# A change to a kernel

A Trainium2 kernel in raw Bass. Each change is traced through the code before it is run; then its result is given, and at the end why.

## The inputs

From the reference program:

~~~python
kernel_name = 'mk_adaln_d1_jaxref_r8_52db2d'
~~~

The reference program's inputs, by name, type and shape:

~~~text
L0_attn_x: float32 [8, 1024, 128]
L0_attn_Wq: float32 [128, 128]
L0_attn_Wk: float32 [128, 128]
L0_attn_Wv: float32 [128, 128]
L0_attn_Wbeta: float32 [128, 16]
L0_attn_b_beta: float32 [16]
L0_attn_Wo: float32 [128, 128]
L0_attn_b_o: float32 [128]
L0_attn_ln_g: float32 [128]
L0_attn_ln_b: float32 [128]
L0_ffn_ln_gamma: float32 [128]
L0_ffn_ln_beta: float32 [128]
L0_ffn_gate_w: float32 [8, 128]
L0_ffn_w1: float32 [8, 256, 128]
L0_ffn_w2: float32 [8, 128, 256]
L0_c: float32 [8, 128]
L0_wmod: float32 [128, 768]
~~~

## The kernel

This version passes the check below. Parts that the changes do not touch are left out, as marked.

~~~python
from contextlib import ExitStack
import concourse.bass as bass
from concourse import mybir
F32 = mybir.dt.float32
F32R = mybir.dt.float32r
U32 = mybir.dt.uint32
ALU = mybir.AluOpType
ACT = mybir.ActivationFunctionType
AX_X = mybir.AxisListType.X
P = 128
TILES = 4
TOK = TILES * P
# ... lines 13 to 19 stand in the diff
    def __add__(self, n):
        return Group(self.b, self.k + n)
    def __sub__(self, n):
        return Group(self.b, self.k - n)
    @property
    def slot(self):
        return self.k % 2
    @property
    def number(self):
        return 2 * self.b + self.k
    @property
    def batch(self):
        return self.b + self.k // 2
def exists(group):
    return not isinstance(group.b, int) or group.number >= 0
def nth(group, per, n):
# ... lines 36 to 42 stand in the diff
    HEADS = wbeta.shape[1]
    D = P // HEADS
    E = gateT.shape[1]
    assert GROUPS == 2 * BATCHES and E == 8
    with ExitStack() as ctx:
        def sb(name, shape, dt=F32):
            return ctx.enter_context(nc.sbuf_tensor(name, shape, dt))
        def psum(name, shape):
            return ctx.enter_context(nc.psum_tensor(name, shape, F32))
        def sem(name):
            return ctx.enter_context(nc.semaphore(name))
        up_ps = psum("up_ps", [P, 3, TOK])
        down_ps = psum("down_ps", [P, 2, TOK])
        ps0 = psum("ps0", [P, TOK])
        ps1 = psum("ps1", [P, TOK])
# ... lines 58 to 63 stand in the diff
        w1_lo = sb("w1_lo", [P, E * 256], F32R)
        w2 = sb("w2", [P, E, 2, P])
        w2_hi = sb("w2_hi", [P, E, 2, P], F32R)
        w2_lo = sb("w2_lo", [P, E, 2, P], F32R)
# ... lines 68 to 70 left out
        Q, K, V, BETA, OUT = range(5)
# ... lines 72 to 75 left out
        cols = sb("cols", [P, 6])
        half_b_beta = sb("half_b_beta", [P, 1])
# ... lines 78 to 85 stand in the diff
        c_sb = sb("c_sb", [P, BATCHES])
        c_tanh = sb("c_tanh", [P, BATCHES])
        c_sig = sb("c_sig", [P, BATCHES])
        silu_c = sb("silu_c", [P, BATCHES])
        mods = sb("mods", [P, 6, BATCHES])
        sign = sb("sign", [P, 2, BATCHES])
        size = sb("size", [P, 2, BATCHES])
        gates = sb("gates", [P, 2, BATCHES])
        row_cols = sb("row_cols", [P, BATCHES, 4])
        scale_h = sb("scale_h", [P, BATCHES])
        rows = sb("rows", [P, BATCHES, 4, P])
# ... lines 97 to 106 left out
        h_hi = sb("h_hi", [P, TOK], F32R)
        h_lo = sb("h_lo", [P, TOK], F32R)
# ... lines 109 to 119 left out
        lnz_mv = sb("lnz_mv", [P, TILES, 2])
        lnz_ve = sb("lnz_ve", [P, TILES])
        lnz_r = sb("lnz_r", [P, TILES])
        nz_tm = sb("nz_tm", [P, TOK])
# ... lines 124 to 131 left out
        h2_tm = sb("h2_tm", [P, TOK])
        ln3_bn = sb("ln3_bn", [P, TILES, 6])
# ... lines 134 to 139 stand in the diff
        top_ids = sb("top_ids", [P, TILES, 8], U32)
        below = sb("below", [P, TILES, E])
# ... lines 142 to 151 left out
        comb_tm = sb("comb_tm", [P, E, TILES])
        comb_em = sb("comb_em", [E * TILES, P])
        comb_row = sb("comb_row", [1, E * TOK])
        h2_hi = sb("h2_hi", [P, 2, TOK], F32R)
        h2_lo = sb("h2_lo", [P, 2, TOK], F32R)
# ... lines 157 to 164 left out
        s_weights = {n: sem("loaded_" + n) for n in
                     ("c", "wmod", "wq", "wk", "wv", "wbeta", "wo", "cols", "gate", "w1", "w2")}
        x_loaded = [sem("x_loaded0"), sem("x_loaded1")]
        row_loaded = sem("row_loaded")
        stored = [sem("stored0"), sem("stored1")]
        ident_zero = sem("ident_zero")
        consts = sem("consts")
# ... lines 172 to 174 left out
        mods_ps_done = sem("mods_ps_done")
        mod_cols_done = sem("mod_cols_done")
        half_b_beta_done = sem("half_b_beta_done")
        attn_split = sem("attn_split")
        row_cols_done = sem("row_cols_done")
        gates_done = sem("gates_done")
        gate_gamma_done = sem("gate_gamma_done")
        gate_ps_done = sem("gate_ps_done")
        gate_split = sem("gate_split")
        rows_ps_done = sem("rows_ps_done")
        rows_done = sem("rows_done")
        w1_hi_done = sem("w1_hi_done")
        w2_hi_done = sem("w2_hi_done")
        w1_split = sem("w1_split")
        w2_split = sem("w2_split")
# ... lines 190 to 198 left out
        h_hi_done = sem("h_hi_done")
        h_lo_done = sem("h_lo_done")
        beta_ps_done = sem("beta_ps_done")
        v_ps_done = sem("v_ps_done")
        k_ps_done = sem("k_ps_done")
        q_ps_done = sem("q_ps_done")
        beta_tanh_done = sem("beta_tanh_done")
        vsum_done = sem("vsum_done")
# ... lines 207 to 219 left out
        lnz_r_done = sem("lnz_r_done")
        nz_done = sem("nz_done")
# ... lines 222 to 231 left out
        ln3_mv_done = sem("ln3_mv_done")
# ... lines 233 to 238 stand in the diff
        below_done = sem("below_done")
# ... lines 240 to 250 left out
        comb_done = sem("comb_done")
        comb_turned = sem("comb_turned")
        comb_em_done = sem("comb_em_done")
        comb_spread = sem("comb_spread")
# ... lines 255 to 284 left out
        def tile(t):
            return slice(t * P, (t + 1) * P)
        def tiles_of(rows):
            return lambda t: rows[:, tile(t)]
# ... lines 289 to 296 left out
        def first_of_all(g):
            return isinstance(g.b, int) and g.number == 0
# ... lines 299 to 312 left out
        def x2_of(g, first=0, width=TOK):
            start = (g.batch % 2) * (2 * TOK) + (g.slot * TOK + first)
            return x2_tm[:, start:start + width] if isinstance(start, int) else x2_tm[:, bass.ds(start, width)]
        def settle(engine):
# ... lines 317 to 323 stand in the diff
        def _(sp):
            def load_x(g):
                if exists(g - 2):
                    sp.wait_ge(n1_done, nth(g - 2, 1, 1))
                    settle(sp)
                    sp.wait_ge(xb_done, nth(g - 2, 1, 1))
                settle(sp)
                sp.dma_start(x_tm[:, g.slot, :], x[g.number]).then_inc(x_loaded[g.slot], 16)
            sp.dma_start(c_sb[:], cT).then_inc(s_weights["c"], 16)
            load_x(Group(0, 0))
            sp.dma_start(wmod_sb[:], wmod).then_inc(s_weights["wmod"], 16)
            sp.dma_start(wbeta_sb[:], wbeta).then_inc(s_weights["wbeta"], 16)
            sp.dma_start(wv_sb[:], wv).then_inc(s_weights["wv"], 16)
            sp.dma_start(attn_w[:, K, :], wk).then_inc(s_weights["wk"], 16)
            sp.dma_start(wq_sb[:], wq).then_inc(s_weights["wq"], 16)
            sp.dma_start(attn_w[:, OUT, :], wo).then_inc(s_weights["wo"], 16)
            load_x(Group(0, 1))
            sp.dma_start(w1[:], w1T).then_inc(s_weights["w1"], 16)
            sp.dma_start(w2[:], w2T).then_inc(s_weights["w2"], 16)
# ... lines 343 to 353 stand in the diff
                    store(experts - 1)
            def store(g):
                sp.wait_ge(out_done, nth(g, 1, 1))
                settle(sp)
                sp.dma_start(out[g.number], out_tm[:, g.slot, :]).then_inc(stored[g.slot], 16)
            run(sp, slot)
            store(Group(BATCHES - 1, 1))
            for p in range(2):
                sp.wait_ge(stored[p], 16 * BATCHES)
        @block.gpsimd
        def _(pool):
            nc.gpsimd.memset(ident[:], 0.0).then_inc(ident_zero, 1)
            pool.wait_ge(ident_zero, 1)
            nc.gpsimd.affine_select(out=ident[:], in_=ident[:], compare_op=ALU.not_equal, fill=1.0, base=0,
                                    pattern=[[-1, P]], channel_multiplier=1).then_inc(consts, 1)
            nc.gpsimd.memset(minus_half[:], -0.5).then_inc(consts, 1)
            nc.gpsimd.iota(expert_ids[:], pattern=[[0, TILES], [1, E]], base=0, channel_multiplier=0,
                           allow_small_or_imprecise_dtypes=True).then_inc(consts, 1)
            nc.gpsimd.memset(mean_w[:], 1.0 / P).then_inc(consts, 1)
            pool.wait_ge(consts, 4)
# ... lines 374 to 405 left out
            def slot(s, experts, late, early):
# ... lines 407 to 413 left out
                if early and s == 1:
                    pool.wait_ge(h_hi_done, nth(early, 1, 1))
                    if exists(early - 1):
                        pool.wait_ge(q_ps_done, nth(early - 1, 1, 1))
                    nc.gpsimd.tensor_tensor(h_lo[:], h_cm[:], h_hi[:].bitcast(F32), ALU.subtract)\
                        .then_inc(h_lo_done, 1)
                if experts:
                    if s == 0:
                        spread(experts, 0)
                    elif s == 1:
                        spread(experts, 1)
                        spread(experts, 2)
                    elif s < 7:
                        spread(experts, s + 1)
                    if s >= 2:
                        add_expert(experts, s - 1)
# ... lines 430 to 437 stand in the diff
                        settle(pool)
                        nc.gpsimd.tensor_tensor(by_tile(xb_tm[:, early.slot, :]), by_tile(x_tm[:, early.slot, :]),
                                                row_of(SHIFT_A, early, TILES), ALU.add).then_inc(xb_done, 1)
                    if s == 6 and has_next(early):
                        ln1_scales(early + 1)
            ln1_scales(Group(0, 0))
            run(pool, slot)
# ... lines 445 to 455 stand in the diff
                act.wait_ge(ln1_nmr_done, nth(g, 1, 1))
                if exists(g - 1):
                    act.wait_ge(n1_turned, nth(g - 1, 1, 1))
                for t in range(TILES):
                    ins = nc.scalar.activation(n1_tm[:, tile(t)], x_tm[:, g.slot, tile(t)], ACT.Identity,
                                               scale=ln1_r[:, t:t + 1], bias=ln1_nmr[:, t:t + 1])
                ins.then_inc(n1_done, 1)
            def gelu(g, e):
                for f in range(2):
# ... lines 465 to 474 left out
                    nc.scalar.activation(gelu_cm[:, e % 2, f, :], up_ps[:, UP_BANK[c], :], ACT.Gelu)\
                        .then_inc(gelu_done, 1)
            def gate_sum(g):
                act.wait_ge(sum_done, nth(g, E - 1, E - 1))
                if exists(g - 1):
                    act.wait_ge(gated_turned, nth(g - 1, 1, 1))
# ... lines 481 to 487 stand in the diff
                        if n:
                            act.wait_ge(squared, nth(late, EXP_SQUARINGS, n))
# ... lines 490 to 495 stand in the diff
                    gelu(late, 0)
                if early and s == 7 and has_next(early):
                    first_norm(early + 1)
                if s == 5 and experts and exists(experts - 1):
                    gate_sum(experts - 1)
                if early:
                    if s == 0:
                        act.wait_ge(n1_turned, nth(early, 1, 1))
                        if first_of_all(early):
                            act.wait_ge(mod_cols_done, 1)
# ... lines 506 to 508 left out
                        nc.scalar.activation(h_cm[:], ps1[:], ACT.Identity, scale=batch_col(scale_h[:], early),
                                             bias=batch_col(mods[:, 0, :], early)).then_inc(h_done, 1)
                        act.wait_ge(h_done, nth(early, 1, 1))
# ... lines 512 to 517 stand in the diff
                            act.wait_ge(half_b_beta_done, 1)
                        if exists(early - 1):
                            act.wait_ge(beta_done, nth(early - 1, 1, 1))
                        nc.scalar.activation(beta_tanh[:], ps1[:], ACT.Tanh, scale=0.5, bias=half_b_beta[:])\
                            .then_inc(beta_tanh_done, 1)
                        act.wait_ge(v_ps_done, nth(early, 1, 1))
                        if exists(early - 1):
# ... lines 525 to 544 stand in the diff
                        if exists(late - 2):
                            act.wait_ge(up_done, nth(late - 2, CHUNKS, CHUNKS))
                        nc.scalar.activation(h2_hi[:, late.slot, :], ps2[:], ACT.Copy).then_inc(h2_hi_done, 1)
                    if s == 6:
                        act.wait_ge(below_done, nth(late, 1, 1))
                        if exists(late - 1):
# ... lines 551 to 561 stand in the diff
        @block.vector
        def _(dve):
            done = [0]
            def then(ins):
                done[0] += 1
                ins.then_inc(setup_step, 1)
                dve.wait_ge(setup_step, done[0])
            def first_stats(g):
                dve.wait_ge(x_loaded[g.slot], turn(g))
                stats(g, tiles_of(x_tm[:, g.slot, :]), ln1_bn, ln1_bn_done, ln1_mv, ln1_mv_done, ln1_nmr_done)
            def stats(g, src, bn, bn_done, mv, mv_done, mv_used):
                settle(dve)
                for t in range(TILES):
                    ins = nc.vector.bn_stats(bn[:, t, :], src(t))
                ins.then_inc(bn_done, 1)
                dve.wait_ge(bn_done, nth(g, 1, 1))
                if exists(g - 1):
                    dve.wait_ge(mv_used, nth(g - 1, 1, 1))
                settle(dve)
# ... lines 581 to 591 stand in the diff
            def repeated(row):
                return row.rearrange("p (h o) -> p h o", o=1).broadcast_to([P, HEADS, D])
            dve.wait_ge(s_weights["wbeta"], 16)
            nc.vector.tensor_copy(by_head(attn_w[:, BETA, :]), repeated(wbeta_sb[:]))
# ... lines 596 to 603 stand in the diff
            then(nc.vector.tensor_copy(by_head(attn_w[:, Q, :]), repeated(head_sums[:, 1, :])))
            dve.wait_ge(s_weights["wk"], 16)
            dve.wait_ge(s_weights["wo"], 16)
# ... lines 607 to 613 stand in the diff
            nc.vector.scalar_tensor_tensor(out=gates[:], in0=size[:], scalar=GATE_FLOOR, in1=sign[:],
                                           op0=ALU.max, op1=ALU.mult).then_inc(gates_done, 1)
            nc.vector.tensor_scalar(row_cols[:, :, SCALE_B], mods[:, 4, :], 1.0, None, ALU.add)
            nc.vector.tensor_copy(row_cols[:, :, SHIFT_B], mods[:, 3, :])
            dve.wait_ge(gates_done, 1)
            nc.vector.tensor_scalar(row_cols[:, :, SCALE_A], gates[:, 0, :], cols[:, 4:5], None, ALU.mult)
            nc.vector.tensor_scalar(row_cols[:, :, SHIFT_A], gates[:, 0, :], cols[:, 5:6], None, ALU.mult)\
                .then_inc(row_cols_done, 1)
            dve.wait_ge(s_weights["gate"], 16)
            nc.vector.tensor_scalar(gate_gamma[:], gate[:], cols[:, 2:3], None, ALU.mult).then_inc(gate_gamma_done, 1)
            dve.wait_ge(consts, 4)
            def normalize(dst, src, mv, r, n_done):
                for t in range(TILES):
                    ins = nc.vector.tensor_scalar(dst[:, tile(t)], src(t), mv[:, t, 0:1], r[:, t:t + 1],
                                                  ALU.subtract, ALU.mult)
                ins.then_inc(n_done, 1)
            def scale_expert(g, e):
                dve.wait_ge(down_done, nth(g, E, e + 1))
                dve.wait_ge(comb_spread, nth(g, E, e + 1))
# ... lines 633 to 655 left out
            def early_work(s, early):
                if s == 4:
# ... lines 658 to 662 left out
                    dve.wait_ge(k_ps_done, nth(early, 1, 1))
                    dve.wait_ge(vsum_done, nth(early, 1, 1))
                    nc.vector.tensor_tensor(kv_cm[:], ps1[:], vsum_cm[:], ALU.mult).then_inc(kv_done, 1)
# ... lines 666 to 670 left out
                    nc.vector.tensor_tensor_scan(state_cm[:, early.slot, :], beta_cm[:], kv_cm[:], start,
                                                 ALU.mult, ALU.add).then_inc(scan_done, 1)
                    dve.wait_ge(scan_done, nth(early, 1, 1))
                    dve.wait_ge(q_ps_done, nth(early, 1, 1))
                    if exists(early - 1):
                        dve.wait_ge(o_lo_done, nth(early - 1, 1, 1))
                    nc.vector.tensor_tensor(o_cm[:], ps0[:], state_cm[:, early.slot, :], ALU.mult)\
                        .then_inc(o_done, 1)
                if s == 5:
# ... lines 680 to 698 stand in the diff
                        dve.wait_ge(z_turned, nth(early - 1, 1, 1))
                    nc.vector.scalar_tensor_tensor(out=z_cm[:], in0=ps1[:], scalar=cols[:, 1:2], in1=h_cm[:],
                                                   op0=ALU.add, op1=ALU.add).then_inc(z_done, 1)
            def late_work(s, late):
                if s == 0:
# ... lines 704 to 713 stand in the diff
                    dve.wait_ge(nza_done, nth(late, 1, 1))
                    dve.wait_ge(xb_done, nth(late, 1, 1))
                    nc.vector.tensor_tensor(x2_of(late), nza_tm[:], xb_tm[:, late.slot, :], ALU.add)\
# ... lines 717 to 720 left out
                if s == 3:
# ... lines 722 to 729 left out
                    nc.vector.tensor_tensor(by_tile(h2_tm[:]), by_tile(n2c_tm[:]), row_of(SHIFT_B, late, TILES),
                                            ALU.add).then_inc(h2_done, 1)
                    dve.wait_ge(h2_done, nth(late, 1, 1))
                    stats(late, tiles_of(h2_tm), ln3_bn, ln3_bn_done, ln3_mv, ln3_mv_done, ln3_ve_done)
# ... lines 734 to 740 stand in the diff
                    nc.vector.tensor_tensor(logits[:], scaled_logits[:],
                                            gate_bias[:].rearrange("p (o e) -> p o e", o=1)
                                            .broadcast_to([P, TILES, E]), ALU.add).then_inc(logits_done, 1)
                    dve.wait_ge(logits_done, nth(late, 1, 1))
                    settle(dve)
                    for t in range(TILES):
                        ins = nc.vector.max(top[:, t, :], logits[:, t, :])
                    ins.then_inc(top_done, 1)
                    dve.wait_ge(top_done, nth(late, 1, 1))
                    nc.vector.tensor_tensor(below[:], logits[:], top[:, :, 0:1].broadcast_to([P, TILES, E]),
                                            ALU.subtract).then_inc(below_done, 1)
                    for t in range(TILES):
                        ins = nc.vector.max_index(top_ids[:, t, :], top[:, t, :], logits[:, t, :])
                    ins.then_inc(top_ids_done, 1)
# ... lines 755 to 760 left out
                    nc.vector.tensor_scalar(exp_den[:], exp_tanh[:], -1.0, 1.0, ALU.mult, ALU.add).then_inc(den_done, 1)
# ... lines 762 to 768 left out
                    nc.vector.scalar_tensor_tensor(out=powers[:, 0], in0=exp_tanh[:], scalar=1.0, in1=exp_rec[:],
                                                   op0=ALU.add, op1=ALU.mult).then_inc(root_done, 1)
                if s == 7:
# ... lines 772 to 781 left out
                    if exists(late - 1):
                        dve.wait_ge(comb_turned, nth(late - 1, 1, 1))
                    nc.vector.tensor_tensor(comb_tm[:].rearrange("p e t -> p t e"), exp_chosen[:],
                                            exp_sum_rec[:].rearrange("p (t o) -> p t o", o=1)
                                            .broadcast_to([P, TILES, E]), ALU.mult).then_inc(comb_done, 1)
            def slot(s, experts, late, early):
                if s == 5 and late:
# ... lines 789 to 794 stand in the diff
                    elif exists(experts - 1):
                        scale_expert(experts - 1, E - 1)
                if early and s == 6 and has_next(early):
                    first_stats(early + 1)
# ... lines 799 to 808 left out
            run(dve, slot)
            scale_expert(Group(BATCHES - 1, 1), E - 1)
            add_residual(Group(BATCHES - 1, 1))
        @block.tensor
        def _(pe):
# ... lines 814 to 822 stand in the diff
                return nc.tensor.matmul(dst, w_hi, x_lo, start=False, stop=True)
            def turn_tiles(dst, src):
                for t in range(TILES):
                    ins = nc.tensor.transpose(dst[:, tile(t)], src[:, tile(t)], ident[:])
                return ins
            def project(dst, which, x_hi, x_lo):
                return product(dst, attn_hi[:, which, :], attn_lo[:, which, :], x_hi[:], x_lo[:])
            def up(g, e):
                if e == 0:
                    pe.wait_ge(h2_hi_done, nth(g, 1, 1))
                    pe.wait_ge(h2_lo_done, nth(g, 1, 1))
                for f in range(2):
                    c = 2 * e + f
                    before, back = chunk_before(c)
                    if exists(g - back):
                        pe.wait_ge(gelu_done, nth(g - back, CHUNKS, before + 1))
                    w = slice(c * P, (c + 1) * P)
                    product(up_ps[:, UP_BANK[c], :], w1_hi[:, w], w1_lo[:, w],
                            h2_hi[:, g.slot, :], h2_lo[:, g.slot, :]).then_inc(up_done, 1)
            def down(g, e):
# ... lines 843 to 847 left out
                if e in SPLIT:
# ... lines 849 to 853 left out
                    for f in range(2):
                        ins = nc.tensor.matmul(dst, w2_hi[:, e, f, :], gelu_lo[:, e % 2, f, :], start=False,
                                               stop=f == 1)
                else:
                    for f in range(2):
                        pe.wait_ge(gelu_done, nth(g, CHUNKS, 2 * e + f + 1))
                        ins = nc.tensor.matmul(dst, w2[:, e, f, :], gelu_cm[:, e % 2, f, :], start=f == 0, stop=f == 1)
                ins.then_inc(down_done, 1)
# ... lines 862 to 888 stand in the diff
                    up(late, 0)
                if s == 0 and late:
                    pe.wait_ge(z_done, nth(late, 1, 1))
                    turn_tiles(ps0, z_cm).then_inc(z_turned, 1)
                if s == 0 and early:
                    pe.wait_ge(n1_done, nth(early, 1, 1))
# ... lines 895 to 921 stand in the diff
                        pe.wait_ge(comb_em_done, nth(late - 1, 1, 1))
                    else:
                        pe.wait_ge(gate_split, 1)
                    turn_tiles(ps2, h2_tm).then_inc(h2_turned, 1)
                if s == 6:
# ... lines 927 to 930 left out
                    if early:
# ... lines 932 to 934 left out
                        project(ps1[:], OUT, o_hi, o_lo).then_inc(out_ps_done, 1)
# ... lines 936 to 946 stand in the diff
    import numpy as np
# ... lines 948 to 950 left out
    def a(name):
        return np.asarray(inputs["L0_" + name])
    x = a("attn_x")
    B, S, C = x.shape
    groups = B * S // TOK
    E, F, _ = a("ffn_w1").shape
    arrays = {
        "x": x.reshape(groups, TILES, P, C).transpose(0, 2, 1, 3).reshape(groups, P, TOK),
# ... lines 959 to 967 stand in the diff
    }
    arrays = {n: np.ascontiguousarray(v) for n, v in arrays.items()}
# ... lines 970 to 977 left out
~~~

## The check

Each version is built for the chip and then run in the instruction-level simulator with its race detector on. The run must end, and the outputs must be finite and agree with the reference within bounds. A version can fail by a data race, a semaphore race, a deadlock, NaN or inf, wrong values, a read of memory that it has not written, or a refusal by the build. The simulator fills memory that was never written with NaN and refuses most reads of bytes that still belong to an earlier tile.

## Change 1, to the kernel above

~~~diff
--- before.py
+++ after.py
@@ -13,7 +13,7 @@
 EPS = 1e-5
 GATE_FLOOR = 0.25
 EXP_SQUARINGS = 2
-SPLIT = (0, 1, 7)
+SPLIT = (0, 1, 3)
 class Group:
     def __init__(self, b, k):
         self.b, self.k = b, k
@@ -36,7 +36,7 @@
     return (2 * per) * group.b + (per * group.k + n)
 def turn(group, by=16):
     return by * group.b + by * (group.k // 2 + 1)
-def adaln_moe_kernel(nc, x, cT, wmod, wq, wk, wv, wbeta, b_beta, wo, b_o, ln_g, ln_b, gamma, beta_, gateT,
+def adaln_moe_kernel(nc, x, cT, wmod, wq, wk, wv, wbeta, b_beta, wo, vectors, gateT,
                      w1T, w2T, out):
     GROUPS = x.shape[0]
     BATCHES = cT.shape[1]
@@ -58,6 +58,7 @@
         ps2 = psum("ps2", [P, TOK])
         ident = sb("ident", [P, P])
         minus_half = sb("minus_half", [P, TILES])
+        table_warm = sb("table_warm", [P, TILES])
         expert_ids = sb("expert_ids", [P, TILES, E])
         w1 = sb("w1", [P, E * 256])
         w1_hi = sb("w1_hi", [P, E * 256], F32R)
@@ -78,8 +79,7 @@
         gate = sb("gate", [P, E])
         gate_gamma = sb("gate_gamma", [P, E])
         gate_mid = sb("gate_mid", [P, E])
-        gate_hi = sb("gate_hi", [P, E], F32R)
-        gate_lo = sb("gate_lo", [P, E], F32R)
+        gate_split_w = sb("gate_split_w", [P, 2, E], F32R)
         gate_bias = sb("gate_bias", [P, E])
         mean_w = sb("mean_w", [P, P])
         wmod_sb = sb("wmod_sb", [P, 6 * P])
@@ -134,6 +134,7 @@
         ln3_mv = sb("ln3_mv", [P, TILES, 2])
         ln3_ve = sb("ln3_ve", [P, TILES])
         ln3_r = sb("ln3_r", [P, TILES])
+        raw_logits = sb("raw_logits", [P, TILES, E])
         scaled_logits = sb("scaled_logits", [P, TILES, E])
         logits = sb("logits", [P, TILES, E])
         top = sb("top", [P, TILES, 8])
@@ -233,6 +234,7 @@
         ln3_ve_done = sem("ln3_ve_done")
         ln3_r_done = sem("ln3_r_done")
         logits_ps_done = sem("logits_ps_done")
+        logits_read = sem("logits_read")
         logits_scaled = sem("logits_scaled")
         logits_done = sem("logits_done")
         top_done = sem("top_done")
@@ -317,7 +319,8 @@
             engine.nop(nofuse=True)
         def by_tile(rows):
             return rows.rearrange("p (t c) -> p t c", t=TILES)
-        ROW_BANKS = [down_ps[:, 0, :], down_ps[:, 1, :], ps2[:]]
+        def row_bank(b):
+            return down_ps[:, b % 2, :]
         def gb_of(g):
             return batch_col(gates[:, 1, :], g)
         @block.sync
@@ -343,11 +346,11 @@
             def slot(s, experts, late, early):
                 if s == 1 and early and has_next(early) and not first_of_all(early):
                     load_x(early + 1)
-                if s == 7 and late:
-                    sp.wait_ge(comb_em_done, nth(late, 1, 1))
+                if s == 0 and experts:
+                    sp.wait_ge(comb_em_done, nth(experts, 1, 1))
                     settle(sp)
-                    if exists(late - 1):
-                        sp.wait_ge(comb_spread, nth(late - 1, E, E))
+                    if exists(experts - 1):
+                        sp.wait_ge(comb_spread, nth(experts - 1, E, E))
                         settle(sp)
                     sp.dma_start(comb_row[0:1, :], comb_em[:]).then_inc(row_loaded, 16)
                 if s == 7 and experts and exists(experts - 1):
@@ -430,8 +433,10 @@
                 if late and s == 4:
                     rstd(late, ln3_mv, ln3_mv_done, ln3_ve, ln3_ve_done, ln3_r, ln3_r_done, logits_scaled)
                 if early:
-                    if s == 5:
+                    if s == (7 if first_of_all(early) else 5):
                         if first_of_all(early):
+                            pool.wait_ge(rows_done, 1)
+                        elif first_of_all(early - 2):
                             pool.wait_ge(rows_done, BATCHES)
                         if exists(early - 2):
                             pool.wait_ge(x2_done, nth(early - 2, 1, 1))
@@ -445,11 +450,12 @@
             add_expert(Group(BATCHES - 1, 1), E - 1)
         @block.scalar
         def _(act):
-            for n, row in enumerate((b_o, gamma, beta_, ln_g, ln_b)):
-                act.dma_start(cols[:, n + 1:n + 2], row.rearrange("(c o) -> c o", o=1)).then_inc(s_weights["cols"], 16)
+            act.dma_start(cols[:, 1:6], vectors).then_inc(s_weights["cols"], 16)
             act.dma_start(cols[:, 0:1], b_beta.rearrange("(h o) -> h o", o=1).broadcast_to([HEADS, D]))\
                 .then_inc(s_weights["cols"], 16)
             act.dma_start(gate[:], gateT).then_inc(s_weights["gate"], 16)
+            act.wait_ge(consts, 4)
+            nc.scalar.activation(table_warm[:], minus_half[:], ACT.Gelu)
             act.wait_ge(s_weights["c"], 16)
             nc.scalar.activation(c_tanh[:], c_sb[:], ACT.Tanh, scale=0.5).then_inc(silu_tanh_done, 1)
             def first_norm(g):
@@ -481,7 +487,13 @@
                 settle(act)
                 nc.scalar.activation(gated_cm[:], sum_cm[:, g.slot, :], ACT.Copy, scale=gb_of(g))\
                     .then_inc(gated_done, 1)
+            def copy_rows(b):
+                act.wait_ge(rows_ps_done, b + 1)
+                nc.scalar.activation(rows[:, b].rearrange("p w c -> p (w c)"), row_bank(b), ACT.Copy)\
+                    .then_inc(rows_done, 1)
             def slot(s, experts, late, early):
+                if late and first_of_all(late) and s < BATCHES - 1:
+                    copy_rows(s + 1)
                 if s == 7 and late:
                     act.wait_ge(root_done, nth(late, 1, 1))
                     for n in range(EXP_SQUARINGS):
@@ -490,6 +502,11 @@
                         elif exists(late - 1):
                             act.wait_ge(exp_sum_done, nth(late - 1, 1, 1))
                         nc.scalar.activation(powers[:, n + 1], powers[:, n], ACT.Square).then_inc(squared, 1)
+                if experts and s == 0:
+                    act.wait_ge(comb_turned, nth(experts, 1, 1))
+                    if exists(experts - 1):
+                        act.wait_ge(row_loaded, nth(experts - 1, 16, 16))
+                    nc.scalar.activation(comb_em[:], ps2[0:E * TILES, 0:P], ACT.Copy).then_inc(comb_em_done, 1)
                 if experts and s < 7:
                     gelu(experts, s + 1)
                 if s == 7 and late:
@@ -512,6 +529,9 @@
                         if exists(early - 1):
                             act.wait_ge(q_ps_done, nth(early - 1, 1, 1))
                         nc.scalar.activation(h_hi[:], h_cm[:], ACT.Copy).then_inc(h_hi_done, 1)
+                        if first_of_all(early):
+                            act.wait_ge(s_weights["w1"], 16)
+                            nc.scalar.activation(w1_hi[:], w1[:], ACT.Copy).then_inc(w1_hi_done, 1)
                     if s == 2:
                         act.wait_ge(beta_ps_done, nth(early, 1, 1))
                         if first_of_all(early):
@@ -525,20 +545,15 @@
                             act.wait_ge(kv_done, nth(early - 1, 1, 1))
                         nc.scalar.activation(vsum_cm[:], ps0[:], ACT.Copy).then_inc(vsum_done, 1)
                         if first_of_all(early):
-                            for b in range(BATCHES):
-                                act.wait_ge(rows_ps_done, b + 1)
-                                nc.scalar.activation(rows[:, b].rearrange("p w c -> p (w c)"), ROW_BANKS[b % 3],
-                                                     ACT.Copy).then_inc(rows_done, 1)
+                            act.wait_ge(s_weights["w2"], 16)
+                            nc.scalar.activation(w2_hi[:], w2[:], ACT.Copy).then_inc(w2_hi_done, 1)
                     if s == 5:
                         act.wait_ge(o_done, nth(early, 1, 1))
                         if exists(early - 1):
                             act.wait_ge(out_ps_done, nth(early - 1, 1, 1))
                         nc.scalar.activation(o_hi[:], o_cm[:], ACT.Copy).then_inc(o_hi_done, 1)
                         if first_of_all(early):
-                            act.wait_ge(s_weights["w1"], 16)
-                            nc.scalar.activation(w1_hi[:], w1[:], ACT.Copy).then_inc(w1_hi_done, 1)
-                            act.wait_ge(s_weights["w2"], 16)
-                            nc.scalar.activation(w2_hi[:], w2[:], ACT.Copy).then_inc(w2_hi_done, 1)
+                            copy_rows(0)
                 if late:
                     if s == 4:
                         act.wait_ge(h2_turned, nth(late, 1, 1))
@@ -551,11 +566,6 @@
                             act.wait_ge(root_done, nth(late - 1, 1, 1))
                         nc.scalar.activation(exp_tanh[:], below[:], ACT.Tanh, scale=0.5 / 2 ** EXP_SQUARINGS)\
                             .then_inc(exp_tanh_done, 1)
-                    if s == 7:
-                        act.wait_ge(comb_turned, nth(late, 1, 1))
-                        if exists(late - 1):
-                            act.wait_ge(row_loaded, nth(late - 1, 16, 16))
-                        nc.scalar.activation(comb_em[:], ps2[0:E * TILES, 0:P], ACT.Copy).then_inc(comb_em_done, 1)
             first_norm(Group(0, 0))
             run(act, slot)
             gate_sum(Group(BATCHES - 1, 1))
@@ -581,11 +591,11 @@
                 for t in range(TILES):
                     ins = nc.vector.bn_aggr(mv[:, t, :], bn[:, t, :])
                 ins.then_inc(mv_done, 1)
+            first_stats(Group(0, 0))
             dve.wait_ge(silu_tanh_done, 1)
             then(nc.vector.tensor_scalar(c_sig[:], c_tanh[:], 0.5, 0.5, ALU.mult, ALU.add))
             nc.vector.tensor_tensor(silu_c[:], c_sb[:], c_sig[:], ALU.mult).then_inc(silu_done, 1)
-            first_stats(Group(0, 0))
-            dve.wait_ge(s_weights["cols"], 96)
+            dve.wait_ge(s_weights["cols"], 32)
             nc.vector.tensor_scalar(half_b_beta[:], cols[:, 0:1], 0.5, None, ALU.mult).then_inc(half_b_beta_done, 1)
             def by_head(row):
                 return row.rearrange("p (h d) -> p h d", h=HEADS)
@@ -596,8 +606,9 @@
             dve.wait_ge(s_weights["wv"], 16)
             nc.vector.tensor_reduce(head_sums[:, 0, :], by_head(wv_sb[:]), AX_X, ALU.add)
             dve.wait_ge(mods_ps_done, 1)
-            then(nc.vector.tensor_copy(mods[:].rearrange("p j b -> p (j b)"), ps0[:, 0:6 * BATCHES]))
-            nc.vector.tensor_scalar(scale_h[:], mods[:, 1, :], 1.0, None, ALU.add).then_inc(mod_cols_done, 1)
+            nc.vector.tensor_copy(mods[:, 0, :], ps0[:, 0:BATCHES])
+            nc.vector.tensor_scalar(scale_h[:], ps0[:, BATCHES:2 * BATCHES], 1.0, None, ALU.add)\
+                .then_inc(mod_cols_done, 1)
             dve.wait_ge(s_weights["wq"], 16)
             then(nc.vector.tensor_reduce(head_sums[:, 1, :], by_head(wq_sb[:]), AX_X, ALU.add))
             nc.vector.tensor_copy(by_head(attn_w[:, V, :]), repeated(head_sums[:, 0, :]))
@@ -607,7 +618,9 @@
             then(nc.vector.tensor_copy(attn_hi[:], attn_w[:]))
             nc.vector.tensor_tensor(attn_lo[:], attn_w[:], attn_hi[:].bitcast(F32), ALU.subtract)\
                 .then_inc(attn_split, 1)
-            gagb = mods[:].rearrange("p (h j) b -> p h j b", j=3)[:, :, 2, :]
+            dve.wait_ge(mods_ps_done, 2)
+            then(nc.vector.tensor_copy(mods[:, 2:].rearrange("p j b -> p (j b)"), ps2[:, 2 * BATCHES:6 * BATCHES]))
+            gagb = mods[:, 2:6:3, :]
             then(nc.vector.tensor_scalar(sign[:], gagb, 0.0, 2.0, ALU.is_ge, ALU.mult))
             then(nc.vector.tensor_scalar(sign[:], sign[:], -1.0, None, ALU.add))
             then(nc.vector.tensor_tensor(size[:], gagb, sign[:], ALU.mult))
@@ -680,19 +693,21 @@
                     dve.wait_ge(o_hi_done, nth(early, 1, 1))
                     nc.vector.tensor_tensor(o_lo[:], o_cm[:], o_hi[:].bitcast(F32), ALU.subtract)\
                         .then_inc(o_lo_done, 1)
-                    if first_of_all(early):
-                        dve.wait_ge(w1_hi_done, 1)
-                        nc.vector.tensor_tensor(w1_lo[:], w1[:], w1_hi[:].bitcast(F32), ALU.subtract)\
-                            .then_inc(w1_split, 1)
-                        dve.wait_ge(w2_hi_done, 1)
-                        nc.vector.tensor_tensor(w2_lo[:], w2[:], w2_hi[:].bitcast(F32), ALU.subtract)\
-                            .then_inc(w2_split, 1)
-                        dve.wait_ge(gate_ps_done, 1)
-                        then(nc.vector.tensor_tensor(gate_mid[:], gate_gamma[:], ps2[:, 0:E], ALU.subtract))
-                        nc.vector.tensor_copy(gate_bias[:], ps2[:, E:2 * E])
-                        then(nc.vector.tensor_copy(gate_hi[:], gate_mid[:]))
-                        nc.vector.tensor_tensor(gate_lo[:], gate_mid[:], gate_hi[:].bitcast(F32), ALU.subtract)\
-                            .then_inc(gate_split, 1)
+                if s == 2 and first_of_all(early):
+                    dve.wait_ge(w1_hi_done, 1)
+                    nc.vector.tensor_tensor(w1_lo[:], w1[:], w1_hi[:].bitcast(F32), ALU.subtract)\
+                        .then_inc(w1_split, 1)
+                if s == 6 and first_of_all(early):
+                    dve.wait_ge(gate_ps_done, 1)
+                    then(nc.vector.tensor_tensor(gate_mid[:], gate_gamma[:], ps2[:, 0:E], ALU.subtract))
+                    nc.vector.tensor_copy(gate_bias[:], ps2[:, E:2 * E])
+                    then(nc.vector.tensor_copy(gate_split_w[:, 0, :], gate_mid[:]))
+                    nc.vector.tensor_tensor(gate_split_w[:, 1, :], gate_mid[:], gate_split_w[:, 0, :].bitcast(F32),
+                                            ALU.subtract).then_inc(gate_split, 1)
+                if s == 7 and first_of_all(early):
+                    dve.wait_ge(w2_hi_done, 1)
+                    nc.vector.tensor_tensor(w2_lo[:], w2[:], w2_hi[:].bitcast(F32), ALU.subtract)\
+                        .then_inc(w2_split, 1)
                 if s == 7:
                     dve.wait_ge(out_ps_done, nth(early, 1, 1))
                     if exists(early - 1):
@@ -704,10 +719,10 @@
                     dve.wait_ge(z_turned, nth(late, 1, 1))
                     stats(late, tiles_of(ps0), lnz_bn, lnz_bn_done, lnz_mv, lnz_mv_done, nz_done)
                 if s == 1:
-                    dve.wait_ge(lnz_r_done, nth(late, 1, 1))
-                    normalize(nz_tm, tiles_of(ps0), lnz_mv, lnz_r, nz_done)
                     dve.wait_ge(nz_done, nth(late, 1, 1))
                     if not exists(late - 1):
+                        dve.wait_ge(rows_done, 1)
+                    elif first_of_all(late - 1):
                         dve.wait_ge(rows_done, BATCHES)
                     nc.vector.tensor_tensor(by_tile(nza_tm[:]), by_tile(nz_tm[:]), row_of(SCALE_A, late, TILES),
                                             ALU.mult).then_inc(nza_done, 1)
@@ -734,7 +749,11 @@
                 if s == 6:
                     dve.wait_ge(logits_ps_done, nth(late, 1, 1))
                     dve.wait_ge(ln3_r_done, nth(late, 1, 1))
-                    nc.vector.tensor_tensor(scaled_logits[:], ps2[:, 0:TILES * E].rearrange("p (t e) -> p t e", e=E),
+                    nc.vector.tensor_reduce(raw_logits[:], ps2[:, 0:2 * TILES * E]
+                                            .rearrange("p (t w e) -> p t e w", w=2, e=E), AX_X, ALU.add)\
+                        .then_inc(logits_read, 1)
+                    dve.wait_ge(logits_read, nth(late, 1, 1))
+                    nc.vector.tensor_tensor(scaled_logits[:], raw_logits[:],
                                             ln3_r[:].rearrange("p (t o) -> p t o", o=1).broadcast_to([P, TILES, E]),
                                             ALU.mult).then_inc(logits_scaled, 1)
                     dve.wait_ge(logits_scaled, nth(late, 1, 1))
@@ -789,6 +808,9 @@
                     dve.wait_ge(h2_hi_done, nth(late, 1, 1))
                     nc.vector.tensor_tensor(h2_lo[:, late.slot, :], ps2[:], h2_hi[:, late.slot, :].bitcast(F32),
                                             ALU.subtract).then_inc(h2_lo_done, 1)
+                if s == 1 and late:
+                    dve.wait_ge(lnz_r_done, nth(late, 1, 1))
+                    normalize(nz_tm, tiles_of(ps0), lnz_mv, lnz_r, nz_done)
                 if experts:
                     if s:
                         scale_expert(experts, s - 1)
@@ -814,9 +836,10 @@
             pe.wait_ge(s_weights["wmod"], 16)
             pe.wait_ge(silu_done, 1)
             for n in range(6):
-                ins = nc.tensor.matmul(ps0[:, n * BATCHES:(n + 1) * BATCHES], wmod_sb[:, n * P:(n + 1) * P], silu_c[:],
+                ins = nc.tensor.matmul((ps0 if n < 2 else ps2)[:, n * BATCHES:(n + 1) * BATCHES], wmod_sb[:, n * P:(n + 1) * P], silu_c[:],
                                        start=True, stop=True)
-            ins.then_inc(mods_ps_done, 1)
+                if n in (1, 5):
+                    ins.then_inc(mods_ps_done, 1)
             def product(dst, w_hi, w_lo, x_hi, x_lo):
                 nc.tensor.matmul(dst, w_hi, x_hi, start=True, stop=False)
                 nc.tensor.matmul(dst, w_lo, x_hi, start=False, stop=False)
@@ -862,27 +885,36 @@
             def turn_gated(g):
                 pe.wait_ge(gated_done, nth(g, 1, 1))
                 turn_tiles(ps0, gated_cm).then_inc(gated_turned, 1)
-            def make_rows():
-                pe.wait_ge(row_cols_done, 1)
-                for b in range(BATCHES):
-                    if b >= 3:
-                        pe.wait_ge(rows_done, b - 2)
-                    for j in range(4):
-                        ins = nc.tensor.matmul(ROW_BANKS[b % 3][:, j * P:(j + 1) * P],
-                                               row_cols[:, b, j:j + 1].broadcast_to([P, P]), ident[:],
-                                               start=True, stop=True)
-                    ins.then_inc(rows_ps_done, 1)
+            def make_rows(b):
+                if b == 0:
+                    pe.wait_ge(row_cols_done, 1)
+                if b >= 2:
+                    pe.wait_ge(rows_done, b - 1)
+                for j in range(4):
+                    ins = nc.tensor.matmul(row_bank(b)[:, j * P:(j + 1) * P],
+                                           row_cols[:, b, j:j + 1].broadcast_to([P, P]), ident[:],
+                                           start=True, stop=True)
+                ins.then_inc(rows_ps_done, 1)
             def slot(s, experts, late, early):
+                if late and first_of_all(late) and s < BATCHES - 1:
+                    make_rows(s + 1)
+                if experts and s < 7:
+                    up(experts, s + 1)
+                if s == 0 and experts:
+                    pe.wait_ge(comb_done, nth(experts, 1, 1))
+                    nc.tensor.transpose(ps2[0:E * TILES, 0:P], comb_tm[:].rearrange("p e t -> p (e t)"), ident[:])\
+                        .then_inc(comb_turned, 1)
                 if s == 6 and late:
                     if not exists(late - 1):
                         pe.wait_ge(gate_split, 1)
                     pe.wait_ge(h2_lo_done, nth(late, 1, 1))
                     for t in range(TILES):
-                        hi, lo = h2_hi[:, late.slot, tile(t)], h2_lo[:, late.slot, tile(t)]
-                        ins = product(ps2[:, t * E:(t + 1) * E], hi, lo, gate_hi[:], gate_lo[:])
+                        both = ps2[:, 2 * t * E:2 * (t + 1) * E]
+                        nc.tensor.matmul(both, h2_hi[:, late.slot, tile(t)],
+                                         gate_split_w[:].rearrange("p w e -> p (w e)"), start=True, stop=False)
+                        ins = nc.tensor.matmul(both[:, 0:E], h2_lo[:, late.slot, tile(t)], gate_split_w[:, 0, :],
+                                               start=False, stop=True)
                     ins.then_inc(logits_ps_done, 1)
-                if experts and s < 7:
-                    up(experts, s + 1)
                 if s == 7 and late:
                     if not exists(late - 1):
                         pe.wait_ge(w1_split, 1)
@@ -895,27 +927,6 @@
                     if not exists(early - 1):
                         pe.wait_ge(consts, 4)
                     turn_tiles(ps1, n1_tm).then_inc(n1_turned, 1)
-                if s == 2 and early:
-                    if not exists(early - 1):
-                        pe.wait_ge(attn_split, 1)
-                    pe.wait_ge(h_hi_done, nth(early, 1, 1))
-                    pe.wait_ge(h_lo_done, nth(early, 1, 1))
-                    project(ps1[:], BETA, h_hi, h_lo).then_inc(beta_ps_done, 1)
-                    if late:
-                        pe.wait_ge(nz_done, nth(late, 1, 1))
-                    project(ps0[:], V, h_hi, h_lo).then_inc(v_ps_done, 1)
-                if s == 3 and early:
-                    pe.wait_ge(beta_tanh_done, nth(early, 1, 1))
-                    project(ps1[:], K, h_hi, h_lo).then_inc(k_ps_done, 1)
-                    pe.wait_ge(vsum_done, nth(early, 1, 1))
-                    project(ps0[:], Q, h_hi, h_lo).then_inc(q_ps_done, 1)
-                    if first_of_all(early):
-                        make_rows()
-                        pe.wait_ge(rows_done, BATCHES)
-                        pe.wait_ge(gate_gamma_done, 1)
-                        nc.tensor.matmul(ps2[:, 0:E], mean_w[:], gate_gamma[:], start=True, stop=True)
-                        nc.tensor.matmul(ps2[:, E:2 * E], cols[:, 3:4].broadcast_to([P, P]), gate[:],
-                                         start=True, stop=True).then_inc(gate_ps_done, 1)
                 if s == 4 and late:
                     pe.wait_ge(h2_done, nth(late, 1, 1))
                     if exists(late - 1):
@@ -936,11 +947,28 @@
                 if experts:
                     if s == 0 and not exists(experts - 1):
                         pe.wait_ge(w2_split, 1)
+                        pe.wait_ge(rows_done, BATCHES)
                     down(experts, s)
-                if s == 7 and late:
-                    pe.wait_ge(comb_done, nth(late, 1, 1))
-                    nc.tensor.transpose(ps2[0:E * TILES, 0:P], comb_tm[:].rearrange("p e t -> p (e t)"), ident[:])\
-                        .then_inc(comb_turned, 1)
+                if s == 2 and early:
+                    if not exists(early - 1):
+                        pe.wait_ge(attn_split, 1)
+                    pe.wait_ge(h_hi_done, nth(early, 1, 1))
+                    pe.wait_ge(h_lo_done, nth(early, 1, 1))
+                    project(ps1[:], BETA, h_hi, h_lo).then_inc(beta_ps_done, 1)
+                    if late:
+                        pe.wait_ge(nz_done, nth(late, 1, 1))
+                    project(ps0[:], V, h_hi, h_lo).then_inc(v_ps_done, 1)
+                if s == 3 and early:
+                    pe.wait_ge(beta_tanh_done, nth(early, 1, 1))
+                    project(ps1[:], K, h_hi, h_lo).then_inc(k_ps_done, 1)
+                    pe.wait_ge(vsum_done, nth(early, 1, 1))
+                    project(ps0[:], Q, h_hi, h_lo).then_inc(q_ps_done, 1)
+                    if first_of_all(early):
+                        make_rows(0)
+                        pe.wait_ge(gate_gamma_done, 1)
+                        nc.tensor.matmul(ps2[:, 0:E], mean_w[:], gate_gamma[:], start=True, stop=True)
+                        nc.tensor.matmul(ps2[:, E:2 * E], cols[:, 3:4].broadcast_to([P, P]), gate[:],
+                                         start=True, stop=True).then_inc(gate_ps_done, 1)
             run(pe, slot)
             turn_gated(Group(BATCHES - 1, 1))
 def kernel(**inputs):
@@ -959,9 +987,8 @@
         "cT": a("c").T,
         "wmod": a("wmod"),
         "wq": a("attn_Wq"), "wk": a("attn_Wk"), "wv": a("attn_Wv"), "wbeta": a("attn_Wbeta"),
-        "b_beta": a("attn_b_beta"), "wo": a("attn_Wo"), "b_o": a("attn_b_o"),
-        "ln_g": a("attn_ln_g"), "ln_b": a("attn_ln_b"),
-        "gamma": a("ffn_ln_gamma"), "beta_": a("ffn_ln_beta"),
+        "b_beta": a("attn_b_beta"), "wo": a("attn_Wo"),
+        "vectors": np.stack([a("attn_b_o"), a("ffn_ln_gamma"), a("ffn_ln_beta"), a("attn_ln_g"), a("attn_ln_b")], 1),
         "gateT": a("ffn_gate_w").T,
         "w1T": a("ffn_w1").transpose(2, 0, 1).reshape(C, E * F),
         "w2T": a("ffn_w2").reshape(E, C, F // P, P).transpose(3, 0, 2, 1),
~~~

### Trace

1. Inventory in diff order.
   - `SPLIT` becomes (0, 1, 3). Five vector arguments become one `vectors`.
   - `table_warm`, `raw_logits`, `gate_split_w` and semaphore `logits_read` are added.
   - Row banks shrink to the two of `down_ps`.
   - SP: the `comb_row` load moves from s 7 of late to s 0 of experts.
   - Pool: the first `xb_tm` moves to s 7, with thinner `rows_done` waits.
   - ACT: one vector DMA, a warm Gelu, `copy_rows`, and moved `comb_em`, `w1_hi`, `w2_hi` copies.
   - DVE: setup order, split `mods` evacuation, moved low parts, summed logits, moved `normalize`.
   - PE: `mods` in ps0 and ps2, `make_rows(b)`, paired gate matmuls, moved projections, moved comb transpose.
   - Host: `vectors` stack.

2. Vectors. The old columns 1..5 were b_o, gamma, beta, ln_g, ln_b. The stack with axis 1 gives [128, 5] in that order, and `cols[:, 1:6]` takes it. Two DMAs at 16 each give 32, the full sum that `wait_ge(s_weights["cols"], 32)` needs. A partial count of one DMA cannot pass it. The argument order matches the printed dictionary. Closed.

3. Warm Gelu: `minus_half` is written by Pool and `consts` reaches 4 only after all four Pool increments. `table_warm` has no printed reader. Pool's setup before that count waits only on itself, so ACT is released.

4. `mods`. PE columns n = 0, 1 go to ps0, count 1; n = 2..5 go to ps2, count 2. After count 1 DVE reads ps0 while PE writes another bank. `mods[:, 0, :]` comes from ps0 columns 0..B-1 and `scale_h` from B..2B-1. `mod_cols_done` rides on the second; the Trainium skill page on the tensor engine states the VectorE queue is strict FIFO, and both writers are on it. `mods[:, 2:]` holds four rows from ps2 columns 2B..6B-1. `mods[:, 2:6:3, :]` is rows 2 and 5, the same as the old view. Row 1 is no longer written; printed readers take 0, 3, 4, 2, 5. The `then` round waits before `sign` is formed.
   Who overwrites ps0? V at s 2, after `attn_split`, later on DVE than both ps0 reads. ps2 is next written by the gate matmuls after `row_cols_done`, later than the mods copy. Closed.

5. DVE's removed `then` on the mods copy: did it protect `head_sums[:, 0, :]`? The copy into `attn_w[:, V, :]` still follows `then(tensor_reduce(head_sums[:, 1, :]...))`, whose wait is on a later instruction of the same queue. Closed.

6. Rows, with B batches. `make_rows(0)` runs in first early s 3 and `copy_rows(0)` in s 5. When group 0 is late, slot s makes and copies b = s+1 on both engines. b = 1: bank 1, fresh. b = 2: bank 0, waits `rows_done` 1, which is copy 0. b = 3: bank 1, waits 2, copy 1. Last b = B-1 waits B-2. This fits slots 0..7 for B up to 9. `down(experts, 0)` of group 0 waits `rows_done` B before overwriting those banks. ACT begins the slot with its copy, and PE begins with the matching rows, so neither holds the other.

7. Row readers. Group 0's `xb_tm` at s 7 waits 1 and uses batch 0. Group 1 is also batch 0. Group 2 is batch 1; `first_of_all(early - 2)` gives the B wait. Would a register `b` defeat it? `exists(experts - 1)` is always true for a register, so experts = 0 must be a static trip, and its early is group 2. The body of `run` is left out, but existing `not exists(experts - 1)` guards need that peeling. DVE: late 0 waits 1, late 1 waits B, also a static trip. `load_x` of group 2 at early 1 s 1 waits `xb_done` of group 0, issued one slot before. Closed.

8. Weights. `w1_hi` on ACT s 0, `w1_lo` on DVE s 2, consumer `up(late, 0)` waits `w1_split`. `w2_hi` on ACT after `vsum_cm`, `w2_lo` on DVE s 7, consumer waits `w2_split`. The SP loads depend on neither. `gate_ps_done` comes from PE s 3 and is read at DVE s 6; PE's next ps2 write, late s 4, waits `gate_split` after both PSUM reads.

9. Logits. For t = 0 `both` is columns 0..15; for t = 3, 48..63. The first matmul writes hi·Ghi and hi·Glo with start; the second adds lo·Ghi to the lower eight. The PSUM page says start clears bits of the whole bank, not data, so t = 1's start leaves t = 0's finished sums. No group is open across another's start. The reduce view "p t e w" over w adds both halves: three products, as `product` made. A single PSUM input and an fp32 SBUF output are legal for DVE. `logits_read` orders `raw_logits` before its reader; the next group's write follows the earlier `logits_scaled` wait. Does stop=False on the upper eight matter? That page says last_mm has no observable effect on hardware, and the second matmul of each tile has stop=True.

10. Comb path for g = experts at s 0. DVE `comb_done(g)` was issued at s 7 as late. PE: `up(g, 1)`, then the transpose; ACT: wait `comb_turned`, copy; SP: wait `comb_em_done`, DMA; Pool spreads. Can `up(g, 1)` block it? It needs g's earlier gelu, issued by ACT at s 7 through `gelu(late, 0)`, ahead of this ACT wait. `comb_em` reuse waits `row_loaded(g-1)`; `comb_row` reuse waits all E spreads of g-1, the last at s 6. ps2 is free since `comb_done` follows `logits_read`. `turn_tiles(ps2, h2_tm)` at s 4 waits `comb_em_done(late-1)`, exactly g. The next `comb_tm` write waits `comb_turned(g)`. The last group has its own experts trip. No cycle.

11. PE order. At s 2 `down(2)` precedes BETA; it needs gelu chunk 6, issued at ACT s 1, before ACT's `beta_ps_done` wait. At s 3 `down(3)` precedes K and Q; gelu 3 is at ACT s 2, ahead of that slot's beta wait. The splitting lines for e = 3 (465 to 474, 843 to 853) are left out; parity is 1, as for 7, and no printed line fixes the 7. The moved `normalize` still waits `lnz_r_done`, and `late_work` waits `nz_done` before `nza_tm`; the prior `nza_done` wait protects `nz_tm`.

12. Weighing: no certain or possible fault was reached. The riskiest new access is `make_rows` reusing `down_ps` across trips; `pe.wait_ge(rows_done, b - 1)` and `pe.wait_ge(rows_done, BATCHES)` close it. The remaining doubt is the hidden bookkeeping for `SPLIT`. The forecast is a pass.

Verdict before the run: it passes the check (chance of passing: 82 in 100).

### Result

The version passed the check.

## Why change 1 passed

A near version failed with a data race:

~~~text
PsumBankConflict: PSUM bank conflict (core 0): DVE READ(ps0) and the earlier PE WRITE(ps0) both use PSUM bank 5, partitions 0-31, and nothing orders them: the earlier instruction is PE instruction #6 and engine DVE is only synchronized with PE instructions through #2.
Prior Instruction I-3501 :  PE Matmult out=[dt.float32@ps0_set+40:[[512, 128], [1, 8]]] in=[dt.float32@silu_c_set:[[8, 128], [1, 8]], dt.float32@wmod_sb_set+640:[[768, 128], [1, 128]]] start_tensor_calc=True stop_tensor_calc=True tile_size=(128, 128) tile_position=(0, 0)  update:S[mods_ps_done]++1
[cut]
~~~

From that version to this one (the hunks that bear on the fault; 10 others are left out):

~~~diff
--- before.py
+++ after.py
@@ -620,5 +620,5 @@
                 .then_inc(attn_split, 1)
             dve.wait_ge(mods_ps_done, 2)
-            then(nc.vector.tensor_copy(mods[:, 2:].rearrange("p j b -> p (j b)"), ps0[:, 2 * BATCHES:6 * BATCHES]))
+            then(nc.vector.tensor_copy(mods[:, 2:].rearrange("p j b -> p (j b)"), ps2[:, 2 * BATCHES:6 * BATCHES]))
             gagb = mods[:, 2:6:3, :]
             then(nc.vector.tensor_scalar(sign[:], gagb, 0.0, 2.0, ALU.is_ge, ALU.mult))
@@ -836,5 +837,5 @@
             pe.wait_ge(silu_done, 1)
             for n in range(6):
-                ins = nc.tensor.matmul(ps0[:, n * BATCHES:(n + 1) * BATCHES], wmod_sb[:, n * P:(n + 1) * P], silu_c[:],
+                ins = nc.tensor.matmul((ps0 if n < 2 else ps2)[:, n * BATCHES:(n + 1) * BATCHES], wmod_sb[:, n * P:(n + 1) * P], silu_c[:],
                                        start=True, stop=True)
                 if n in (1, 5):
~~~

The easiest place to break is the early release of the first modulation columns. PE now increments `mods_ps_done` at n = 1 and again at n = 5, and DVE may read `ps0` once the count is 1.

In the near version all six matmuls wrote `ps0`. Its message says DVE was synchronized with PE only through #2, while PE #6 wrote `ps0_set+40` in bank 5. With 8 batches, offset 40 is n = 5, and #2 is n = 1. The columns read and written differ, but the bank does not. The message reports a conflict by bank and partitions 0-31, and the Trainium skill's PSUM page gives the same rule: guard by bank and quadrant, not by address.

Here `(ps0 if n < 2 else ps2)` sends n = 2 to 5 to another bank. After count 1, PE has no unfinished write to `ps0` from this loop. DVE reads `ps2` only after `dve.wait_ge(mods_ps_done, 2)`, and `tensor_copy` takes its source there. The message does not print the DVE instruction. It is likely one of the two reads after the wait for 1, the copy into `mods[:, 0, :]` or the `scale_h` computation.

The starting kernel also wrote all six into `ps0`, but its single increment came after the sixth, so its wait for 1 covered them all. A collision of the near version on a chip is not run.

The trace in hindsight. The forecast was right. Step 4 decided it: it put n = 0, 1 in `ps0`, n = 2 to 5 in `ps2`, and noted that DVE reads one bank while PE writes the other.

Step 7 is false in "issued one slot before": group 0's `xb_tm` write is at early 0, s 7, and the load of group 2 is at early 1, s 1, two slots later. The order still holds.

Step 12 ranked `make_rows` as riskiest; the near run failed at the `mods` banks instead. The message gives 8 batches, so slots 0 to 6 make rows 1 to 7, within step 6's bound. Steps 7, 10 and 11 leaned on left-out lines: the trips of `run`, the `up_ps` banks and the `SPLIT` bookkeeping. The pass settles these for the simulator.

To carry over. To carry over: when one completion count over a series of matmuls is split so that a reader may start early, check that the matmuls after the first increment write a different PSUM bank, or at least a different quadrant, from the one being read, or wait for that read, even where the columns are disjoint.
